# A change to a kernel

A Trainium2 kernel in raw Bass. Each change is traced through the code before it is run; then its result is given, and at the end why.

## The inputs

From the reference program:

~~~python
kernel_name = 'mk_xattn_ffn_d1_seqx_r8_f1d4cc'
~~~

The reference program's inputs, by name, type and shape:

~~~text
x: float32 [16, 64, 512]
ctx_4096: float32 [16, 64, 512]
fside_Bx32xSxS2_0: float32 [16, 32, 64, 64]
mask_BxSxS2_bk0: bool [16, 64, 64]
L0_xattn_Wq: float32 [512, 4096]
L0_xattn_Wk: float32 [512, 4096]
L0_xattn_Wv: float32 [512, 4096]
L0_xattn_Wo: float32 [4096, 512]
L0_ffn_base_W: float32 [512, 512]
L0_ffn_base_b: float32 [512]
L0_ffn_router_W: float32 [15, 512]
L0_ffn_router_b: float32 [15]
L0_ffn_A: float32 [8, 16, 512]
L0_ffn_B: float32 [8, 512, 16]
L0_ffn_expert_map: int32 [15]
~~~

## The kernel

This version passes the check below. Parts that the changes do not touch are left out, as marked.

~~~python
from contextlib import ExitStack
import concourse.bass as bass
from concourse import mybir
F32 = mybir.dt.float32
F32R = mybir.dt.float32r
U32 = mybir.dt.uint32
U8 = mybir.dt.uint8
I32 = mybir.dt.int32
ALU = mybir.AluOpType
ACT = mybir.ActivationFunctionType
AX = mybir.AxisListType
P = 128
B, S, D, H, DH = 16, 64, 512, 32, 128
T = B * S
NT = T // P
DC = D // P
HALF = T // 2
NB = B // 2
NP = H // 2
E, R, NR = 8, 16, 15
ER = E * R
ARW = 256
SCALE = float(DH) ** -0.5
LORA_SCALE = 2.0
EPS = 1e-5
NEG = -1e30
SLOT = {1: 0, 2: 1, 6: 2, 7: 3, 5: 4, 3: 5, 4: 6}
PROD = {k: p for p, k in SLOT.items()}
TW = {2: 1, 3: 0, 4: 2, 6: 3}
RAW = {0: (0, 0), 1: (1, 0), 5: (1, 1)}
NV, NK, NQ = 16, 16, 16
NBLK = NV + NK + NQ
NSET = 4 + NK + NQ
Q0 = NV + NK - 1
QA = NV + NK
def is_q(n):
    return n == Q0 or n > QA
def block_of_q(m):
    return QA + m if m else Q0
def wset(n):
    return n // 4 if n < NV else n - 12
def last_of(w):
    return 4 * w + 3 if w < 4 else w + 12
def tokens_of(n):
    return n if n < 4 else (n + 1) % 4
ORDER = [(1, 1), (0, 2), (1, 2), (0, 4), (0, 3), (0, 7), (1, 6), (1, 7), (2, 1), (2, 2), (1, 5), (1, 3), (2, 6),
# ... lines 47 to 52 left out
DONE = {step: i + 1 for i, step in enumerate(ORDER)}
FIRST_TURN = [0, 1, 4, 6, 10, 12, 14, 16]
SECOND_TURN = [2, 3, 5, 7, 11, 13, 15, 17]
AGAIN = (8, 9)
NTURN = 18
SUM_ORDER = [1, 2, 3, 0, 4, 5, 6, 7]
NFW = DC + DC // 2 + 1
NX = 4
NRB = NT // 2
RB = 11
BASE = 16512
def xattn_ffn(nc, x, ctx_in, bias_in, mask_in, Wq, Wk, Wv, Wo, base_W, base_b, router_W, router_b,
# ... lines 65 to 77 left out
    v_hbm = nc.dram_tensor("v_hbm", (H // 4, NT, P, 4 * DH), F32).ap()
    k_hbm = nc.dram_tensor("k_hbm", (H, P, T), F32).ap()
    with ExitStack() as stack:
        def at(name, offset, shape, dt=F32):
            return nc.alloc_sbuf_tensor_at(name, shape, dt, offset=BASE + offset)
        def bank(name):
            return stack.enter_context(nc.psum_tensor(name, [P, 512], F32))
        def sem(name):
            return stack.enter_context(nc.semaphore(name))
# ... lines 87 to 121 left out
        ar = [at("ar_hi", R2, [P, DC, ARW], F32R), at("ar_lo", R2 + 4096, [P, DC, ARW], F32R)]
# ... lines 123 to 136 left out
        b12 = [at("b12_hi", R4 + 16384, [P, 2, HALF], F32R), at("b12_lo", R4 + 20480, [P, 2, HALF], F32R)]
# ... lines 138 to 177 left out
        pG = [pP[0], pP[1], pO[0], pO[1]]
# ... lines 179 to 183 left out
        def x_bank(n):
            return pP[0] if n > QA else (pP[0], pY[0])[n % 2]
        def y_bank(n):
            return pP[1] if n > QA else (pP[1], pY[1])[n % 2]
        def first_turn(j):
            return (pS, pO[0])[j % 2]
        def second_turn(j):
            return (pT_, pO[1])[j % 2]
# ... lines 192 to 210 left out
        b12_h, b12_l, a21_h, a21_l = sem("b12_h"), sem("b12_l"), sem("a21_h"), sem("a21_l")
# ... lines 212 to 228 left out
        def ffn_weight(n, part):
            src = pW[n]
            if n < DC // 2:
                c = 2 * n
                return (ar[part][:, c:c + 2, 0:ER + NR],
                        src[:, :].rearrange("p (c n) -> p c n", c=2)[:, :, 0:ER + NR])
            if n < NFW - 1:
                return fw[part][:, n - DC // 2, :], src[:, :]
            return bt[part][:, :], src[:, :]
        def of_parity(o, slot, i):
            return o[:, slot, :].rearrange("p (t i q) -> p t i q", i=2, q=S)[:, :, i, :]
        def raw_of(w):
            return (wv_raw, HALF) if w < 4 else (wk_raw[w % 2], DH)
        def raw_block(w, r, c):
            raw, width = raw_of(w)
            return raw[:, 2 * r:2 * r + 2, c * width:(c + 1) * width]
        def tw_of(w):
            return twv if w < 4 else twk
        def w_source(w, slot):
            return tw_of(w)[:, TW[slot], :, :] if slot in TW else raw_block(w, *RAW[slot])
        def w_part(w, part):
            return ((wv_hi, wv_lo) if w < 4 else (wk_hi, wk_lo))[part]
        def a_part(j, part):
            return ((co_hi, co_lo) if j < 4 else (xo_hi, xo_lo))[part]
        def tile_cols(j):
            return slice(j % 4 * P, (j % 4 + 1) * P)
        def piece(n, i):
            if is_q(n):
                return q[:, i % 2, i // 2 * HALF:(i // 2 + 1) * HALF]
            return stage[n % 2][i][:, :]
        def wait_piece(eng, n, i):
            if not is_q(n):
                if n >= 2:
                    eng.wait_ge(put[n % 2][i], 16 * (n // 2))
            elif n > QA:
                eng.wait_ge(s_full, 2 * (n - QA) - 1 + i % 2)
        def wait_raw(eng, w, *blocks):
            if w == 0:
                for r, c in blocks:
                    eng.wait_ge(ld_v0[r][c], 16)
            elif w < 4:
                eng.wait_ge(ld_wv, 16 * w)
            else:
                eng.wait_ge(ld_wk[w % 2], 16 * ((w - 4) // 2 + 1))
        def next_set(n):
            return wset(n + 1) if n + 1 < NBLK and wset(n + 1) != wset(n) else None
        def late_set(n):
            return wset(n) if n > 0 and wset(n - 1) != wset(n) else None
        def prep_at(n):
            if 18 <= n < 30 and n % 3 == 0:
                return 4 + (n - 18) // 3
            return None
        @block.sync
        def _(sp):
            def load_wv0(r, c):
                sp.dma_start(raw_block(0, r, c), wv_d[:, 2 * r:2 * r + 2, c * HALF:(c + 1) * HALF]
                             ).then_inc(ld_v0[r][c], 16)
            def load_ctx(t):
                sp.dma_start(ctx[:, t, :], ctx_d[:, t, :]).then_inc(ld_ctx[t], 16)
            def load_wv(w):
                sp.wait_ge(w_lo[5], w)
                sp.wait_ge(tw_made, 4 * w)
                sp.dma_start(wv_raw[:, :, :], wv_d[:, :, 2 * w * HALF:2 * (w + 1) * HALF]).then_inc(ld_wv, 16)
            def load_wk(w):
                if w >= 6:
                    sp.wait_ge(w_lo[5], w - 1)
                    sp.wait_ge(tw_made, 4 * (w - 1))
                n = w + 12
                src, m = (wq_d, max(n - QA, 0)) if is_q(n) else (wk_d, min(n - NV, NK - 1))
                sp.dma_start(wk_raw[w % 2][:, :, :], src[:, :, 2 * m * DH:2 * (m + 1) * DH]
                             ).then_inc(ld_wk[w % 2], 16)
            def load_bias(h):
                for f in range(2):
                    for i in range(2):
                        sp.dma_start(bias[h % 2][64 * f:64 * f + 64, i::2, :], bias_d[f, i, h]
                                     ).then_inc(ld_bias[h % 2], 16)
            def load_wo(i):
                sp.dma_start(wo_raw[:, :, :], wo_d[:, 2 * i:2 * i + 2, :]).then_inc(ld_wo, 16)
            def load_k(i):
                sp.dma_start(k[:, :, :], k_hbm[2 * i:2 * i + 2].rearrange("h p t -> p h t")).then_inc(ld_k, 16)
            def load_v(i):
                sp.dma_start(v[:, :, :], v_hbm[i // 2, :, :, i % 2 * 2 * DH:(i % 2 + 1) * 2 * DH]
                             .rearrange("t p n -> p t n")).then_inc(ld_v, 16)
            def store(n, i, made_):
                sp.wait_ge(made_, n + 1)
                if n < NV:
                    dst = v_hbm[n // 4 * 2 + i % 2, tokens_of(n) + 4 * (i // 2)]
                else:
                    dst = k_hbm[min(n - NV, NK - 1) * 2 + i % 2, :, i // 2 * HALF:(i // 2 + 1) * HALF]
                sp.dma_start(dst, stage[n % 2][i][:, :]).then_inc(put[n % 2][i], 16)
# ... lines 319 to 329 left out
            for n in range(QA):
                if n == Q0:
                    for i in range(4):
                        sp.wait_ge(put[1][i], 16 * (Q0 // 2))
                        sp.wait_ge(put[0][i], 16 * (NV // 2 + 1))
                    load_k(0)
                if 0 < n:
# ... lines 337 to 417 left out
            def rstd_of(n):
                pool.wait_ge(ve_made, n + 1)
                b = n % NX
                nc.gpsimd.tensor_tensor(rstd[:, b:b + 1], ve[:, b:b + 1], mhalf[:, :], ALU.pow).then_inc(rstd_made, 1)
# ... lines 422 to 441 left out
            def add_mask(h):
                pool.wait_ge(ld_bias[h % 2], 64 * (h // 2 + 1))
                b = bias[h % 2]
                nc.gpsimd.tensor_tensor(b[:, :, :], b[:, :, :], madd[:, :, :], ALU.add).then_inc(bias_made, 1)
# ... lines 446 to 473 left out
        def _(act):
            act.wait_ge(made0, 2)
            nc.scalar.activation(warm[:, :], mhalf[:, :], ACT.Exp).then_inc(warmed, 1)
            def copy_p1(n):
                act.wait_ge(prod, DONE[n, 1])
                if n >= 2:
                    act.wait_ge(c11_made, n)
                nc.scalar.copy(c1_s[:, :], x_bank(n)[:, :]).then_inc(c1_made, 1)
            def copy_u(n):
                act.wait_ge(prod, DONE[n, 6])
                if n >= 2:
                    act.wait_ge(c21_made, n - 1)
                nc.scalar.copy(u_s[n % 2][:, :], x_bank(n)[:, :]).then_inc(u_made, 1)
            def copy_v(n):
                act.wait_ge(prod, DONE[n, 5])
                if n >= 1:
                    act.wait_ge(c22_made, n)
                nc.scalar.copy(v_s[:, :], x_bank(n)[:, :]).then_inc(v_made, 1)
            def copy_c12(n):
                act.wait_ge(prod, DONE[n, 3])
                wait_piece(act, n, 1)
                nc.scalar.copy(piece(n, 1), x_bank(n)[:, :]).then_inc(c12_made, 1)
            def higher(w, slot):
                if w >= 1 and w != 4:
                    act.wait_ge(prod, DONE[last_of(w - 1), PROD[slot]])
                if slot in TW:
                    act.wait_ge(tw_made, 4 * w + 1 + TW[slot])
                else:
                    wait_raw(act, w, RAW[slot])
                nc.scalar.copy(w_part(w, 0)[:, slot, :, :], w_source(w, slot)).then_inc(w_hi[slot], 1)
            def first_high(j):
                act.wait_ge(turned, FIRST_TURN[j] + 1)
                nc.scalar.copy(a_part(j, 0)[:, 0:2, :, tile_cols(j)],
                               first_turn(j)[:, :].rearrange("p (k c t) -> p k c t", k=2, c=2)).then_inc(a01_hi, 1)
            def rows_out(j):
                act.wait_ge(turned, AGAIN[1] + 1 if j == 0 else SECOND_TURN[j] + 1)
                if j != 1:
                    act.wait_ge(sum_step, 4 * SUM_ORDER.index(j))
                nc.scalar.copy(low[j // 4][:, :, :], second_turn(j)[:, :].rearrange("p (c t) -> p c t", c=DC)
                               ).then_inc(low_made, 1)
            def last_high(j):
                cols = tile_cols(j)
                act.wait_ge(turned, SECOND_TURN[j] + 1)
                nc.scalar.copy(a_part(j, 0)[:, 6, :, cols],
                               second_turn(j)[:, 2 * P:4 * P].rearrange("p (c t) -> p c t", c=2)).then_inc(a6_hi, 1)
            def sums_high(j):
                act.wait_ge(sum_step, 4 * (SUM_ORDER.index(j) + 1))
                nc.scalar.copy(a_part(j, 0)[:, 2:6, :, tile_cols(j)], sums_a[j // 4][:, :, :, :]).then_inc(as_hi, 1)
            def piece_of_first(i, p, bank_, made_):
                act.wait_ge(prod, DONE[0, p])
                nc.scalar.copy(piece(0, i), bank_[:, :]).then_inc(made_, 1)
            first_high(0)
            higher(0, 0)
            first_high(1)
            higher(0, 1)
            last_high(0)
            act.wait_ge(turned, SECOND_TURN[0] + 1)
            nc.scalar.copy(a21[0][:, :, :], second_turn(0)[:, 0:2 * P].rearrange("p (c t) -> p c t", c=2)
                           ).then_inc(a21_h, 1)
            wait_raw(act, 0, (0, 1))
            nc.scalar.copy(b12[0][:, :, :], raw_block(0, 0, 1)).then_inc(b12_h, 1)
            rows_out(1)
            last_high(1)
            piece_of_first(0, 2, pP[0], c11_made)
            copy_p1(1)
            higher(0, 5)
            sums_high(1)
            piece_of_first(2, 4, pP[1], c21_made)
            higher(0, 3)
            piece_of_first(1, 3, pP[0], c12_made)
            higher(0, 2)
            piece_of_first(3, 7, pP[1], c22_made)
            first_high(2)
            copy_u(1)
            rows_out(2)
            last_high(2)
            higher(0, 4)
            copy_p1(2)
            sums_high(2)
            copy_v(1)
            higher(0, 6)
            copy_c12(1)
            copy_u(2)
            first_high(3)
            rows_out(3)
            last_high(3)
            copy_v(2)
            sums_high(3)
            for n in range(3, QA):
                w, late, j = next_set(n), late_set(n), prep_at(n)
                copy_p1(n)
                if w is not None:
# ... lines 566 to 588 left out
                if w is not None:
                    higher(w, 4)
            def exp(h):
                act.wait_ge(sub_made, h + 1)
                nc.scalar.activation(pr[h % 2][:, :, :], pr[h % 2][:, :, :], ACT.Exp).then_inc(exp_made, 1)
            def turned_p(h):
                act.wait_ge(t_full, h + 1)
                if h >= 2:
                    act.wait_ge(o_full, 2 * (h - 1))
                nc.scalar.copy(pT[h % 2][:, :, :], pT_of[h % 2][:, :].rearrange("p (j q) -> p j q", q=64)
                               ).then_inc(t_made, 1)
            def o_high(h):
                i, s = h // 2, h % 2
                for n in range(2):
                    act.wait_ge(o_full, 2 * h + n + 1)
                    if s == 0 and n == 0 and i >= 1:
                        act.wait_ge(y_full, NT * i)
                    nc.scalar.copy(of_parity(oT[0], s, n), pO_of[s][n][:, :].rearrange("p (t q) -> p t q", q=S)
                                   ).then_inc(o_hi, 1)
            def wo_high(i):
                act.wait_ge(ld_wo, 16 * (i + 1))
                if i >= 2:
                    act.wait_ge(y_full, NT * (i - 1))
                nc.scalar.copy(wo[i % 2][0][:, :, :], wo_raw[:, :, :]).then_inc(wo_h, 1)
            def split_ffn(n):
                act.wait_ge(fw_full, n + 1)
                dst, src = ffn_weight(n, 0)
                if n == NFW - 1:
                    nc.scalar.mul(dst, src, LORA_SCALE).then_inc(fw_hi, 1)
                else:
                    nc.scalar.copy(dst, src).then_inc(fw_hi, 1)
            n, w, late = QA, next_set(QA), late_set(QA)
            copy_p1(n)
            higher(w, 0)
            copy_c12(n - 1)
            higher(late, 5)
            higher(w, 1)
            higher(late, 6)
            copy_u(n)
            higher(w, 2)
            exp(0)
            higher(w, 3)
            copy_v(n)
            higher(w, 4)
            copy_c12(n)
            higher(w, 5)
            exp(1)
            higher(w, 6)
            n, w = QA + 1, next_set(QA + 1)
            copy_p1(n)
            higher(w, 0)
            higher(w, 1)
            copy_u(n)
            higher(w, 2)
            higher(w, 3)
            wo_high(0)
            copy_v(n)
            higher(w, 4)
            copy_c12(n)
            higher(w, 5)
            higher(w, 6)
            def higher_of(w, slot):
                if w is not None:
                    higher(w, slot)
            for i in range(NP - 2):
# ... lines 654 to 660 left out
                copy_p1(n)
                exp(h + 2)
                higher_of(w, 0)
                exp(h + 3)
                higher_of(w, 1)
                copy_u(n)
                higher_of(w, 2)
                higher_of(w, 3)
                copy_v(n)
                higher_of(w, 4)
                wo_high(i + 1)
# ... lines 672 to 674 left out
            h = 2 * (NP - 2)
            turned_p(h)
            turned_p(h + 1)
            o_high(h)
            o_high(h + 1)
            exp(h + 2)
            split_ffn(0)
            split_ffn(1)
            exp(h + 3)
            split_ffn(2)
            split_ffn(3)
            wo_high(NP - 1)
            turned_p(h + 2)
            turned_p(h + 3)
            split_ffn(4)
            split_ffn(5)
            o_high(h + 2)
            o_high(h + 3)
            split_ffn(6)
            for i in range(NT + 1):
                if i < NT:
                    b = i % NX
                    act.wait_ge(shift_made, i + 1)
                    if i >= NX:
                        act.wait_ge(turned, NTURN + i - NX + 1)
                    nc.scalar.activation(xn2[:, b, :], y[:, i, :], ACT.Identity, scale=rstd[:, b:b + 1],
                                         bias=shift[:, b:b + 1]).then_inc(xn2_made, 1)
                if i >= 1:
                    t = i - 1
                    act.wait_ge(turned, NTURN + t + 1)
                    nc.scalar.copy(xT_hi[:, :, t * P:(t + 1) * P],
                                   pTurn[t % 2][:, :].rearrange("p (c t) -> p c t", c=DC)).then_inc(turned_hi, 1)
            for n in range(NT // NRB):
# ... lines 708 to 710 left out
            for t in range(NT):
                act.wait_ge(hwT_full, t + 1)
                nc.scalar.copy(hwT_hi[:, t % 2, :], pTurn[t % 2][:, 0:P]).then_inc(hwT_h, 1)
        @block.vector
        def _(dve):
            def lower(dst, src, hi, done):
                nc.vector.tensor_tensor(dst, src, hi.bitcast(F32), ALU.subtract).then_inc(done, 1)
            def lower_w(w, slot):
                dve.wait_ge(w_hi[slot], w + 1)
                lower(w_part(w, 1)[:, slot, :, :], w_source(w, slot), w_part(w, 0)[:, slot, :, :], w_lo[slot])
            def make_c11(n):
                dve.wait_ge(prod, DONE[n, 2])
                dve.wait_ge(c1_made, n)
                wait_piece(dve, n, 0)
                nc.vector.tensor_tensor(piece(n, 0), y_bank(n)[:, :], c1_s[:, :], ALU.add).then_inc(c11_made, 1)
            def make_c22(n):
                dve.wait_ge(prod, DONE[n, 7])
                dve.wait_ge(v_made, n)
                wait_piece(dve, n, 3)
                nc.vector.tensor_tensor(piece(n, 3), y_bank(n)[:, :], v_s[:, :], ALU.add).then_inc(c22_made, 1)
            def make_c21(n):
                dve.wait_ge(prod, DONE[n, 4])
                wait_piece(dve, n, 2)
                nc.vector.tensor_tensor(piece(n, 2), y_bank(n)[:, :], u_s[n % 2][:, :], ALU.add).then_inc(c21_made, 1)
            def first_low(j):
                cols = tile_cols(j)
                dve.wait_ge(a01_hi, j + 1)
                lower(a_part(j, 1)[:, 0:2, :, cols], first_turn(j)[:, :].rearrange("p (k c t) -> p k c t", k=2, c=2),
                      a_part(j, 0)[:, 0:2, :, cols], a01_lo)
            def last_low(j):
                cols = tile_cols(j)
                dve.wait_ge(a6_hi, j + 1)
                lower(a_part(j, 1)[:, 6, :, cols], second_turn(j)[:, 2 * P:4 * P].rearrange("p (c t) -> p c t", c=2),
                      a_part(j, 0)[:, 6, :, cols], a6_lo)
            def sums_of_a(j):
                low_, s, k = low[j // 4], sums_a[j // 4], SUM_ORDER.index(j)
                one = first_turn(j)[:, :].rearrange("p (k c t) -> p k c t", k=2, c=2)
                dve.wait_ge(low_made, k + 1)
                if k >= 1:
                    dve.wait_ge(as_lo, k)
                nc.vector.tensor_tensor(s[:, 2, :, :], low_[:, 0:2, :], low_[:, 2:4, :], ALU.add).then_inc(sum_step, 1)
                if j >= 3:
                    first_low(j)
                dve.wait_ge(sum_step, 4 * k + 1)
                nc.vector.tensor_tensor(s[:, 0, :, :], s[:, 2, :, :], one[:, 0, :, :], ALU.subtract
                                        ).then_inc(sum_step, 1)
                nc.vector.tensor_tensor(s[:, 1, :, :], one[:, 0, :, :], low_[:, 0:2, :], ALU.subtract
                                        ).then_inc(sum_step, 1)
                dve.wait_ge(sum_step, 4 * k + 2)
                nc.vector.tensor_tensor(s[:, 3, :, :], one[:, 1, :, :], s[:, 0, :, :], ALU.subtract
                                        ).then_inc(sum_step, 1)
                if j >= 1:
                    last_low(j)
            def sums_low(j):
                cols = tile_cols(j)
                dve.wait_ge(as_hi, SUM_ORDER.index(j) + 1)
                lower(a_part(j, 1)[:, 2:6, :, cols], sums_a[j // 4][:, :, :, :], a_part(j, 0)[:, 2:6, :, cols], as_lo)
            def sums(n, t):
                nc.vector.bn_stats(st[:, n % NX, :], y[:, t, :]).then_inc(ln_step, 1)
            def aggregate(n):
                nc.vector.bn_aggr(mv[:, n % NX, :], st[:, n % NX, :]).then_inc(ln_step, 1)
            def plus_eps(n):
                b = n % NX
                nc.vector.tensor_scalar(ve[:, b:b + 1], mv[:, b, 1:2], EPS, None, ALU.add
                                        ).then_inc(ve_made, 1)
            def moments(n):
                dve.wait_ge(ln_step, 2 * n + 1)
                aggregate(n)
            def add_eps(n):
                dve.wait_ge(ln_step, 2 * n + 2)
                plus_eps(n)
            def moments_of_x(n):
                for m, t in ((2 * n, n), (2 * n + 1, n + 4)):
                    dve.wait_ge(ld_x[t], 16)
                    sums(m, t)
                for m in (2 * n, 2 * n + 1):
                    dve.wait_ge(ln_step, 4 * n + m - 2 * n + 1)
                    aggregate(m)
                for m in (2 * n, 2 * n + 1):
                    dve.wait_ge(ln_step, 4 * n + m - 2 * n + 3)
                    plus_eps(m)
            def normalise(n):
                for m, t in ((2 * n, n), (2 * n + 1, n + 4)):
                    b = m % NX
                    dve.wait_ge(rstd_made, m + 1)
                    if m >= NX:
                        dve.wait_ge(turned, 10 + m - NX + 1)
                    nc.vector.tensor_scalar(xn[:, b, :], y[:, t, :], mv[:, b, 0:1], rstd[:, b:b + 1],
                                            ALU.subtract, ALU.mult).then_inc(xn_made, 1)
            def first_t3():
                for rc in ((0, 1), (1, 1)):
                    dve.wait_ge(ld_v0[rc[0]][rc[1]], 16)
                nc.vector.tensor_tensor(twv[:, 0, :, :], raw_block(0, 1, 1), raw_block(0, 0, 1), ALU.subtract
                                        ).then_inc(tw_made, 1)
            def first_t2():
                dve.wait_ge(tw_made, 1)
                nc.vector.tensor_tensor(twv[:, 1, :, :], twv[:, 0, :, :], raw_block(0, 0, 0), ALU.add
                                        ).then_inc(tw_made, 1)
            def first_t1():
                nc.vector.tensor_tensor(twv[:, 2, :, :], raw_block(0, 0, 1), raw_block(0, 0, 0), ALU.subtract
                                        ).then_inc(tw_made, 1)
            def first_t4():
                dve.wait_ge(tw_made, 2)
                nc.vector.tensor_tensor(twv[:, 3, :, :], raw_block(0, 1, 0), twv[:, 1, :, :], ALU.subtract
                                        ).then_inc(tw_made, 1)
            lower_w(0, 0)
            first_low(0)
            first_low(1)
            lower_w(0, 1)
            dve.wait_ge(a21_h, 1)
            last_low(0)
            lower(a21[1][:, :, :], second_turn(0)[:, 0:2 * P].rearrange("p (c t) -> p c t", c=2), a21[0][:, :, :],
                  a21_l)
            dve.wait_ge(b12_h, 1)
            lower(b12[1][:, :, :], raw_block(0, 0, 1), b12[0][:, :, :], b12_l)
            sums_of_a(1)
            lower_w(0, 5)
            sums_low(1)
            first_t3()
            first_t2()
            lower_w(0, 3)
            lower_w(0, 2)
            make_c11(1)
            first_low(2)
            first_t1()
            first_t4()
            lower_w(0, 4)
            sums_of_a(2)
            make_c11(2)
            sums_low(2)
            lower_w(0, 6)
            make_c22(1)
            sums_of_a(3)
            make_c21(1)
            make_c22(2)
            sums_low(3)
            for n in range(3, QA):
                w, late, j = next_set(n), late_set(n), prep_at(n)
                if w is not None:
                    lower_w(w, 0)
                if late is not None:
                    lower_w(late, 5)
                make_c11(n)
                if w is not None:
                    lower_w(w, 1)
                make_c21(n - 1)
                if late is not None:
                    lower_w(late, 6)
                if j is not None:
                    sums_of_a(j)
                if w is not None:
                    lower_w(w, 2)
                    lower_w(w, 3)
                if j is not None:
                    sums_low(j)
                if n == 5:
                    sums_of_a(0)
                make_c22(n)
                if n == 5:
                    sums_low(0)
# ... lines 871 to 879 left out
                if 17 <= n < 29 and n % 3 == 2:
                    normalise((n - 17) // 3)
            def split_ffn(n):
                dve.wait_ge(fw_hi, n + 1)
                dst, src = ffn_weight(n, 1)
                hi, _ = ffn_weight(n, 0)
                if n == NFW - 1:
                    nc.vector.scalar_tensor_tensor(out=dst, in0=src, scalar=LORA_SCALE, in1=hi.bitcast(F32),
                                                   op0=ALU.mult, op1=ALU.subtract).then_inc(fw_lo, 1)
                else:
                    lower(dst, src, hi, fw_lo)
            last_pair = NP - 1
            def add_tile(pair, t):
                if pair < 0:
                    return
                dve.wait_ge(y_full, pair * NT + (t + 1))
                src = pL[t % 4] if pair == last_pair else pY[t % 2]
                nc.vector.tensor_tensor(y[:, t, :], y[:, t, :], src[:, :], ALU.add).then_inc(y_added, 1)
            def biased(h):
                dve.wait_ge(s_full, h + 1)
                dve.wait_ge(bias_made, h + 1)
                if h >= 2:
                    dve.wait_ge(t_full, h - 1)
                nc.vector.scalar_tensor_tensor(out=pr[h % 2][:, :, :],
                                               in0=pY[h % 2][:, :].rearrange("p (b k) -> p b k", k=S),
                                               scalar=SCALE, in1=bias[h % 2][:, :, :], op0=ALU.mult,
                                               op1=ALU.add).then_inc(s_read, 1)
            def largest(h):
                dve.wait_ge(s_read, h + 1)
                nc.vector.tensor_reduce(mx[h % 2][:, :], pr[h % 2][:, :, :], AX.X, ALU.max).then_inc(sm_step, 1)
            def less_max(h):
                dve.wait_ge(sm_step, 8 * (h // 2) + h % 2 + 1)
                nc.vector.tensor_tensor(pr[h % 2][:, :, :], pr[h % 2][:, :, :],
                                        mx[h % 2][:, :].unsqueeze(2).to_broadcast([P, NB, S]),
                                        ALU.subtract).then_inc(sub_made, 1)
            def add_up(h):
                c = 8 * (h // 2) + 3 * (h % 2) + 2
                dve.wait_ge(exp_made, h + 1)
                nc.vector.tensor_reduce(sm[h % 2][:, :], pr[h % 2][:, :, :], AX.X, ALU.add).then_inc(sm_step, 1)
                dve.wait_ge(sm_step, c + 1)
                nc.vector.reciprocal(rs[h % 2][:, :], sm[h % 2][:, :]).then_inc(sm_step, 1)
                dve.wait_ge(sm_step, c + 2)
                nc.vector.tensor_tensor(rs[h % 2][:, :], rs[h % 2][:, :], some[:, :], ALU.mult).then_inc(sm_step, 1)
            def weights(h):
                dve.wait_ge(sm_step, 8 * (h // 2) + 3 * (h % 2) + 5)
                nc.vector.tensor_tensor(pr[h % 2][:, :, :], pr[h % 2][:, :, :],
                                        rs[h % 2][:, :].unsqueeze(2).to_broadcast([P, NB, S]),
                                        ALU.mult).then_inc(p_made, 1)
            def o_low(h, n):
                s = h % 2
                dve.wait_ge(o_hi, 2 * h + n + 1)
                lower(of_parity(oT[1], s, n), pO_of[s][n][:, :].rearrange("p (t q) -> p t q", q=S),
                      of_parity(oT[0], s, n), o_lo)
            def lower_wo(i):
                dve.wait_ge(wo_h, i + 1)
                hi, lo = wo[i % 2]
                lower(lo[:, :, :], wo_raw[:, :, :], hi[:, :, :], wo_l)
            def lower_of(w, slot):
                if w is not None:
                    lower_w(w, slot)
            n, w, late = QA, next_set(QA), late_set(QA)
            lower_w(w, 0)
            lower_w(late, 5)
            make_c11(n)
            lower_w(w, 1)
            make_c21(n - 1)
            lower_w(late, 6)
            biased(0)
            lower_w(w, 2)
            largest(0)
            biased(1)
            less_max(0)
            largest(1)
            lower_w(w, 3)
            less_max(1)
            make_c22(n)
            lower_w(w, 4)
            add_up(0)
            lower_w(w, 5)
            make_c21(n)
            n, w2 = QA + 1, next_set(QA + 1)
            weights(0)
            lower_w(w, 6)
            lower_w(w2, 0)
            make_c11(n)
            add_up(1)
            lower_w(w2, 1)
            weights(1)
            lower_w(w2, 2)
            lower_w(w2, 3)
            make_c22(n)
            lower_w(w2, 4)
            lower_wo(0)
            lower_w(w2, 5)
            make_c21(n)
            lower_w(w2, 6)
            for i in range(NP - 2):
# ... lines 977 to 987 left out
                o_low(h + 1, 0)
                make_c11(n)
                o_low(h + 1, 1)
                lower_of(w, 0)
                add_up(h + 2)
                weights(h + 2)
                add_up(h + 3)
# ... lines 995 to 1028 left out
            biased(h + 3)
            split_ffn(0)
            largest(h + 3)
            add_tile(i, 0)
            split_ffn(1)
            less_max(h + 3)
            add_tile(i, 1)
            add_up(h + 2)
            add_tile(i, 2)
            weights(h + 2)
            add_tile(i, 3)
            add_up(h + 3)
            split_ffn(2)
            add_tile(i, 4)
            weights(h + 3)
            split_ffn(3)
            add_tile(i, 5)
            add_tile(i, 6)
            add_tile(i, 7)
            lower_wo(NP - 1)
            o_low(h + 2, 0)
            o_low(h + 2, 1)
            split_ffn(4)
            split_ffn(5)
            o_low(h + 3, 0)
            o_low(h + 3, 1)
            split_ffn(6)
            dve.wait_ge(sel_made, E)
            for part in range(2):
                ins = nc.vector.memset(ar[part][:, :, ER + NR:ARW].bitcast(U32), 0)
            ins.then_inc(sel_made, 1)
            def chain(ins, n):
                ins.then_inc(r_step, 1)
                dve.wait_ge(r_step, n + 1)
            def two(bank_):
                return bank_[:, :].rearrange("p (t n) -> p t n", t=2)
            def keep(k):
                n = k * RB
                tiles = slice(k * NRB, (k + 1) * NRB)
                dve.wait_ge(g_full, (k + 1) * NRB)
                for i in (2 * k, 2 * k + 1):
                    ins = nc.vector.tensor_tensor(lg[:, 2 * i:2 * i + 2, :], two(pG[i])[:, :, ER:ER + NR],
                                                  rb[:, :].unsqueeze(1).to_broadcast([P, 2, NR]), ALU.add)
                    chain(ins, n + i - 2 * k)
# ... lines 1073 to 1120 left out
            def lower_hw(t):
                dve.wait_ge(hwT_h, t + 1)
                lower(hwT_lo[:, t % 2, :], pTurn[t % 2][:, 0:P], hwT_hi[:, t % 2, :], hwT_l)
            def plus_bb(t):
                nc.vector.tensor_tensor(y[:, t, :], y[:, t, :], bb[:, :], ALU.add).then_inc(yb_made, 1)
# ... lines 1126 to 1142 left out
        def _(pe):
            def product(bank_, pairs, first=True, last=True, read_between=False):
                terms = [(a[i], b[j]) for a, b in pairs for i, j in ((0, 0), (1, 0), (0, 1))]
                for n, (a, b) in enumerate(terms):
                    mm = nc.tensor.matmul(bank_, a, b, start=first and n == 0, stop=last and n == len(terms) - 1,
                                          skip_group_check=read_between)
                return mm
            def of_slots(j, slot, w):
                cols, hi, lo = tile_cols(j), w_part(w, 0), w_part(w, 1)
                return [((co_hi[:, slot, c, cols], co_lo[:, slot, c, cols]), (hi[:, slot, c, :], lo[:, slot, c, :]))
                        for c in range(2)]
            def times(n, p):
                w, slot = wset(n), SLOT[p]
                pe.wait_ge(w_lo[slot], w + 1)
                if n < 4 or n in (7, Q0):
                    j = 7 if n == Q0 else n % 7
                    if 2 <= slot <= 5:
                        pe.wait_ge(as_lo, SUM_ORDER.index(j) + 1)
                    else:
                        pe.wait_ge(a6_lo if slot == 6 else a01_lo, j + 1)
                if p in (1, 2):
                    before = n - 1 if n > QA else n - 2
                    if n == 2:
                        pe.wait_ge(c12_made if p == 1 else c22_made, 1)
                    elif before >= 0:
                        pe.wait_ge(c12_made if p == 1 else c21_made, before + 1)
                else:
                    pe.wait_ge({6: c1_made, 7: c11_made, 5: u_made, 3: v_made, 4: c22_made}[p],
                               n + 1 if p in (7, 4) else n)
                hi, lo = w_part(w, 0), w_part(w, 1)
                if n < NV:
                    pairs = of_slots(tokens_of(n), slot, w)
                else:
                    ah, al = (xo_hi, xo_lo) if is_q(n) else (co_hi, co_lo)
                    pairs = [((hi[:, slot, c, :], lo[:, slot, c, :]), (ah[:, slot, c, :], al[:, slot, c, :]))
                             for c in range(2)]
                dst = (x_bank if p in (1, 6, 5, 3) else y_bank)(n)
                product(dst[:, :], pairs, first=p in (1, 2, 7), last=p in (2, 3, 4), read_between=True).then_inc(prod, 1)
            def turn(src, dst):
                for c in range(DC):
                    mm = nc.tensor.transpose(dst[:, c * P:(c + 1) * P], src[:, c * P:(c + 1) * P], ident[:, :])
                mm.then_inc(turned, 1)
            def turn_ctx(t, dst):
                pe.wait_ge(ld_ctx[t], 16)
                turn(ctx[:, t, :], dst)
            def turn_pair(j):
# ... lines 1189 to 1198 left out
                else:
# ... lines 1200 to 1202 left out
                    turn(xn[:, (m + 1) % NX, :], second_turn(j))
            def warm_up(count):
                for _ in range(count):
                    nc.tensor.transpose(pY[1][:, 0:P], ident[:, :], ident[:, :])
            pe.wait_ge(made, 1)
            cols0 = tile_cols(0)
            a21_b12 = [((a21[0][:, c, :], a21[1][:, c, :]), (b12[0][:, c, :], b12[1][:, c, :])) for c in range(2)]
            a11_b12 = [((co_hi[:, 0, c, cols0], co_lo[:, 0, c, cols0]), (b12[0][:, c, :], b12[1][:, c, :]))
                       for c in range(2)]
            a21_b11 = [((a21[0][:, c, :], a21[1][:, c, :]), (wv_hi[:, 0, c, :], wv_lo[:, 0, c, :])) for c in range(2)]
            a22_b21 = [((co_hi[:, 6, c, cols0], co_lo[:, 6, c, cols0]), (wv_hi[:, 1, c, :], wv_lo[:, 1, c, :]))
                       for c in range(2)]
            a12_b22 = [((co_hi[:, 1, c, cols0], co_lo[:, 1, c, cols0]), (wv_hi[:, 5, c, :], wv_lo[:, 5, c, :]))
                       for c in range(2)]
            a22_b22 = [((co_hi[:, 6, c, cols0], co_lo[:, 6, c, cols0]), (wv_hi[:, 5, c, :], wv_lo[:, 5, c, :]))
                       for c in range(2)]
            warm_up(8)
            turn_ctx(0, first_turn(0))
            warm_up(4)
            turn_ctx(1, first_turn(1))
            warm_up(8)
            pe.wait_ge(w_lo[0], 1)
            pe.wait_ge(a01_lo, 1)
            product(pP[0][:, :], of_slots(0, 0, 0), last=False)
            times(1, 1)
            turn_ctx(4, second_turn(0))
            pe.wait_ge(w_lo[1], 1)
            product(pP[0][:, :], of_slots(0, 1, 0), first=False).then_inc(prod, 1)
            times(1, 2)
            turn_ctx(5, second_turn(1))
            pe.wait_ge(a21_l, 1)
            product(pP[1][:, :], a21_b11, last=False)
            pe.wait_ge(a6_lo, 1)
            product(pP[1][:, :], a22_b21, first=False).then_inc(prod, 1)
            pe.wait_ge(c11_made, 1)
            pe.wait_ge(b12_l, 1)
            product(pP[0][:, :], a11_b12, last=False)
            pe.wait_ge(w_lo[5], 1)
            product(pP[0][:, :], a12_b22, first=False).then_inc(prod, 1)
            pe.wait_ge(c21_made, 1)
            product(pP[1][:, :], a21_b12, last=False)
            product(pP[1][:, :], a22_b22, first=False).then_inc(prod, 1)
            turn_pair(2)
            times(1, 6)
# ... lines 1247 to 1271 left out
            def scores(h):
                m, s = h // 2, h % 2
                n = block_of_q(m)
                if s == 0:
                    pe.wait_ge(ld_k, 16 * (m + 1))
                pe.wait_ge(c12_made if s else c11_made, n + 1)
                if m == 0:
                    pe.wait_ge(c21_made if s else c12_made, Q0 + 1)
                elif m == 1:
                    pe.wait_ge(s_read, s + 1)
                else:
                    pe.wait_ge(y_added, NT * (m - 1) - 1 + s)
                for blk in range(NB):
                    if blk == NB // 2:
                        pe.wait_ge(c22_made if s else c21_made, n + 1)
                    for half in range(2):
                        b = 4 * (blk // 2) + 2 * half + blk % 2
                        mm = nc.tensor.matmul(pY[s][64 * half:64 * half + 64, blk * S:(blk + 1) * S],
                                              q[:, s, b * S:(b + 1) * S], k[:, s, b * S:(b + 1) * S],
                                              start=True, stop=True)
                mm.then_inc(s_full, 1)
            def turn_p(h):
                pe.wait_ge(p_made, h + 1)
                if h >= 2:
                    pe.wait_ge(o_lo, 4 * (h // 2))
                for j in range(NB // 2):
                    mm = nc.tensor.transpose(pT_of[h % 2][:, j * P:(j + 1) * P],
                                             pr[h % 2][:, 2 * j:2 * j + 2, :].rearrange("p a k -> p (a k)"), ident[:, :])
                mm.then_inc(t_full, 1)
            def times_v(h):
                s = h % 2
                if s == 0:
                    pe.wait_ge(ld_v, 16 * (h // 2 + 1))
                    pe.wait_ge(t_made, h + 1)
                else:
                    pe.wait_ge(t_made, h + 1)
                for t in range(NT):
                    for d in range(2):
                        for i in range(2):
                            rows = slice(64 * i, 64 * i + 64)
                            mm = nc.tensor.matmul(pO_of[s][i][64 * d:64 * d + 64, t * S:(t + 1) * S],
                                                  v[rows, t, s * DH + 64 * d:s * DH + 64 * d + 64],
                                                  pT[s][rows, t, :], start=True, stop=True)
                            if t == NT - 1 and d == 1:
                                mm.then_inc(o_full, 1)
            def times_wo(pair, t, heads=(0, 1)):
                if pair < last_pair:
                    if t == 0:
                        pe.wait_ge(wo_l, pair + 1)
                        pe.wait_ge(o_lo, 4 * (pair + 1))
                    if t < 2:
                        pe.wait_ge(s_read, 2 * pair + 3 + t)
                    else:
                        pe.wait_ge(y_added, pair * NT + t - 1)
                dst = pL[t % 4] if pair == last_pair else pY[t % 2]
                cols = slice(t * P, (t + 1) * P)
                o, w = oT, wo[pair % 2]
                mm = product(dst[:, :], [((o[0][:, i, cols], o[1][:, i, cols]), (w[0][:, i, :], w[1][:, i, :]))
                                         for i in heads], first=heads[0] == 0, last=heads[-1] == 1)
                if heads[-1] == 1:
                    mm.then_inc(y_full, 1)
            def ffn_weights(n):
                dst = pW[n]
                if n == 0:
                    pe.wait_ge(ld_a, 32)
                    pe.wait_ge(c12_made, NBLK)
                    pe.wait_ge(c21_made, NBLK)
                elif n == DC // 2:
                    pe.wait_ge(ld_ffn, 16 * (1 + DC))
                if n >= 2:
                    pe.wait_ge(fw_lo, n - 1)
                if n < DC // 2:
                    for i in range(2):
                        c = 2 * n + i
                        nc.tensor.transpose(dst[:, i * ARW:i * ARW + ER], a_raw[:, c * P:(c + 1) * P],
                                            ident[:, :])
                        mm = nc.tensor.transpose(dst[:, i * ARW + ER:i * ARW + ER + NR],
                                                 r_raw[:, c * P:(c + 1) * P], ident[0:NR, 0:NR])
                elif n < NFW - 1:
                    d = n - DC // 2
                    for o in range(DC):
                        mm = nc.tensor.transpose(dst[:, o * P:(o + 1) * P], bw_raw[:, o, d * P:(d + 1) * P],
                                                 ident[:, :])
                else:
                    for o in range(DC):
                        mm = nc.tensor.transpose(dst[:, o * P:(o + 1) * P], b_raw[:, o, :], ident[:, :])
                mm.then_inc(fw_full, 1)
            n = QA
            times(n, 1)
            times(n - 1, 3)
            times(n, 2)
            times(n - 1, 4)
            times(n, 6)
            scores(0)
            scores(1)
            for p in (7, 5, 3, 4):
                times(n, p)
            for p in (1, 2, 6, 7, 5, 3, 4):
                times(n + 1, p)
            for i in range(NP - 2):
                n = QA + 2 + i
                h = 2 * i
                turn_p(h)
                turn_p(h + 1)
                scores(h + 2)
                scores(h + 3)
                times_v(h)
                times_v(h + 1)
                for p in (1, 2, 6, 7):
# ... lines 1381 to 1396 left out
            scores(h + 2)
            times_v(h)
            times_v(h + 1)
            scores(h + 3)
            ffn_weights(0)
            ffn_weights(1)
            for t in range(4):
                times_wo(i, t)
            ffn_weights(2)
            ffn_weights(3)
            for t in range(4, NT):
                times_wo(i, t)
            turn_p(h + 2)
            turn_p(h + 3)
            ffn_weights(4)
            ffn_weights(5)
            times_v(h + 2)
            times_v(h + 3)
            ffn_weights(6)
            def turn_last(t):
                pe.wait_ge(xn2_made, t + 1)
                if t >= 2:
                    pe.wait_ge(turned_lo, t - 1)
                turn(xn2[:, t % NX, :], pTurn[t % 2])
            def xt_parts(t):
                cols = slice(t * P, (t + 1) * P)
                return [(xT_hi[:, c, cols], xT_lo[:, c, cols]) for c in range(DC)]
            def h_and_logits(t):
                pe.wait_ge(turned_lo, t + 1)
                if t == 0:
                    pe.wait_ge(fw_lo, NFW)
                    pe.wait_ge(sel_made, E + 1)
                product(pG[t // 2][:, t % 2 * ARW:(t % 2 + 1) * ARW],
                        [(xt, (ar[0][:, c, :], ar[1][:, c, :])) for c, xt in enumerate(xt_parts(t))]
                        ).then_inc(g_full, 1)
            def base(t):
                if t >= 4:
                    pe.wait_ge(out_made, t - 3)
                elif t >= 2:
                    pe.wait_ge(hw_made, NRB)
                product(pF[t % 4][:, :], [(xt, (fw[0][:, c, :], fw[1][:, c, :])) for c, xt in enumerate(xt_parts(t))],
                        last=False)
            def turn_hw(t):
                pe.wait_ge(hw_made, t + 1)
                if t >= 2:
                    pe.wait_ge(hwT_l, t - 1)
                nc.tensor.transpose(pTurn[t % 2][:, 0:P], hw[:, t, :], ident[:, :]).then_inc(hwT_full, 1)
            def lora(t):
                pe.wait_ge(hwT_l, t + 1)
                product(pF[t % 4][:, :], [((hwT_hi[:, t % 2, :], hwT_lo[:, t % 2, :]), (bt[0][:, :], bt[1][:, :]))],
                        first=False).then_inc(f_full, 1)
            pe.wait_ge(wo_l, last_pair + 1)
# ... lines 1449 to 1481 left out
_INS = ["x", "ctx_4096", "fside_Bx32xSxS2_0", "mask_BxSxS2_bk0", "L0_xattn_Wq", "L0_xattn_Wk", "L0_xattn_Wv",
        "L0_xattn_Wo", "L0_ffn_base_W", "L0_ffn_base_b", "L0_ffn_router_W", "L0_ffn_router_b", "L0_ffn_A",
        "L0_ffn_B", "L0_ffn_expert_map"]
def kernel(**inputs):
# ... lines 1486 to 1491 left out
    for name in _INS:
        a = _np.ascontiguousarray(inputs[name])
        arrays[f"in_{name}"] = a
        args.append(nc.dram_tensor(f"in_{name}", a.shape, _mybir.dt.from_np(a.dtype), kind="ExternalInput").ap())
    out = nc.dram_tensor("out_0", (B, S, D), _mybir.dt.float32, kind="ExternalOutput").ap()
# ... lines 1497 to 1500 left out
~~~

## The check

Each version is built for the chip and then run in the instruction-level simulator with its race detector on. The run must end, and the outputs must be finite and agree with the reference within bounds. A version can fail by a data race, a semaphore race, a deadlock, NaN or inf, wrong values, a read of memory that it has not written, or a refusal by the build. The simulator fills memory that was never written with NaN and refuses most reads of bytes that still belong to an earlier tile.

## Change 1, to the kernel above

~~~diff
--- before.py
+++ after.py
@@ -20,6 +20,7 @@
 E, R, NR = 8, 16, 15
 ER = E * R
 ARW = 256
+GW = 144
 SCALE = float(DH) ** -0.5
 LORA_SCALE = 2.0
 EPS = 1e-5
@@ -526,22 +527,22 @@
             higher(0, 0)
             first_high(1)
             higher(0, 1)
+            wait_raw(act, 0, (0, 1))
+            nc.scalar.copy(b12[0][:, :, :], raw_block(0, 0, 1)).then_inc(b12_h, 1)
+            higher(0, 5)
             last_high(0)
             act.wait_ge(turned, SECOND_TURN[0] + 1)
             nc.scalar.copy(a21[0][:, :, :], second_turn(0)[:, 0:2 * P].rearrange("p (c t) -> p c t", c=2)
                            ).then_inc(a21_h, 1)
-            wait_raw(act, 0, (0, 1))
-            nc.scalar.copy(b12[0][:, :, :], raw_block(0, 0, 1)).then_inc(b12_h, 1)
             rows_out(1)
             last_high(1)
             piece_of_first(0, 2, pP[0], c11_made)
             copy_p1(1)
-            higher(0, 5)
+            higher(0, 3)
             sums_high(1)
             piece_of_first(2, 4, pP[1], c21_made)
-            higher(0, 3)
+            higher(0, 2)
             piece_of_first(1, 3, pP[0], c12_made)
-            higher(0, 2)
             piece_of_first(3, 7, pP[1], c22_made)
             first_high(2)
             copy_u(1)
@@ -549,8 +550,8 @@
             last_high(2)
             higher(0, 4)
             copy_p1(2)
+            copy_v(1)
             sums_high(2)
-            copy_v(1)
             higher(0, 6)
             copy_c12(1)
             copy_u(2)
@@ -626,10 +627,10 @@
             higher(late, 6)
             copy_u(n)
             higher(w, 2)
-            exp(0)
             higher(w, 3)
             copy_v(n)
             higher(w, 4)
+            exp(0)
             copy_c12(n)
             higher(w, 5)
             exp(1)
@@ -684,13 +685,13 @@
             split_ffn(2)
             split_ffn(3)
             wo_high(NP - 1)
+            split_ffn(4)
             turned_p(h + 2)
             turned_p(h + 3)
-            split_ffn(4)
             split_ffn(5)
+            split_ffn(6)
             o_high(h + 2)
             o_high(h + 3)
-            split_ffn(6)
             for i in range(NT + 1):
                 if i < NT:
                     b = i % NX
@@ -813,22 +814,22 @@
                 dve.wait_ge(tw_made, 2)
                 nc.vector.tensor_tensor(twv[:, 3, :, :], raw_block(0, 1, 0), twv[:, 1, :, :], ALU.subtract
                                         ).then_inc(tw_made, 1)
+            first_low(0)
             lower_w(0, 0)
-            first_low(0)
             first_low(1)
             lower_w(0, 1)
+            dve.wait_ge(b12_h, 1)
+            lower(b12[1][:, :, :], raw_block(0, 0, 1), b12[0][:, :, :], b12_l)
+            first_t3()
             dve.wait_ge(a21_h, 1)
             last_low(0)
             lower(a21[1][:, :, :], second_turn(0)[:, 0:2 * P].rearrange("p (c t) -> p c t", c=2), a21[0][:, :, :],
                   a21_l)
-            dve.wait_ge(b12_h, 1)
-            lower(b12[1][:, :, :], raw_block(0, 0, 1), b12[0][:, :, :], b12_l)
+            first_t2()
+            lower_w(0, 5)
             sums_of_a(1)
-            lower_w(0, 5)
+            lower_w(0, 3)
             sums_low(1)
-            first_t3()
-            first_t2()
-            lower_w(0, 3)
             lower_w(0, 2)
             make_c11(1)
             first_low(2)
@@ -846,11 +847,14 @@
             sums_low(3)
             for n in range(3, QA):
                 w, late, j = next_set(n), late_set(n), prep_at(n)
+                if n < NV:
+                    make_c11(n)
                 if w is not None:
                     lower_w(w, 0)
                 if late is not None:
                     lower_w(late, 5)
-                make_c11(n)
+                if n >= NV:
+                    make_c11(n)
                 if w is not None:
                     lower_w(w, 1)
                 make_c21(n - 1)
@@ -944,22 +948,22 @@
             lower_w(w, 1)
             make_c21(n - 1)
             lower_w(late, 6)
+            lower_w(w, 2)
+            lower_w(w, 3)
             biased(0)
-            lower_w(w, 2)
+            make_c22(n)
             largest(0)
             biased(1)
             less_max(0)
             largest(1)
-            lower_w(w, 3)
             less_max(1)
-            make_c22(n)
             lower_w(w, 4)
-            add_up(0)
             lower_w(w, 5)
             make_c21(n)
             n, w2 = QA + 1, next_set(QA + 1)
+            add_up(0)
+            lower_w(w, 6)
             weights(0)
-            lower_w(w, 6)
             lower_w(w2, 0)
             make_c11(n)
             add_up(1)
@@ -1044,14 +1048,14 @@
             split_ffn(3)
             add_tile(i, 5)
             add_tile(i, 6)
+            split_ffn(4)
             add_tile(i, 7)
             lower_wo(NP - 1)
             o_low(h + 2, 0)
             o_low(h + 2, 1)
-            split_ffn(4)
-            split_ffn(5)
             o_low(h + 3, 0)
             o_low(h + 3, 1)
+            split_ffn(5)
             split_ffn(6)
             dve.wait_ge(sel_made, E)
             for part in range(2):
@@ -1218,9 +1222,8 @@
                        for c in range(2)]
             warm_up(8)
             turn_ctx(0, first_turn(0))
-            warm_up(4)
+            warm_up(14)
             turn_ctx(1, first_turn(1))
-            warm_up(8)
             pe.wait_ge(w_lo[0], 1)
             pe.wait_ge(a01_lo, 1)
             product(pP[0][:, :], of_slots(0, 0, 0), last=False)
@@ -1361,11 +1364,12 @@
             times(n - 1, 3)
             times(n, 2)
             times(n - 1, 4)
-            times(n, 6)
+            for p in (6, 7, 5):
+                times(n, p)
             scores(0)
             scores(1)
-            for p in (7, 5, 3, 4):
-                times(n, p)
+            times(n, 3)
+            times(n, 4)
             for p in (1, 2, 6, 7, 5, 3, 4):
                 times(n + 1, p)
             for i in range(NP - 2):
@@ -1406,13 +1410,14 @@
             ffn_weights(3)
             for t in range(4, NT):
                 times_wo(i, t)
+                if t == 5:
+                    ffn_weights(4)
             turn_p(h + 2)
             turn_p(h + 3)
-            ffn_weights(4)
             ffn_weights(5)
+            ffn_weights(6)
             times_v(h + 2)
             times_v(h + 3)
-            ffn_weights(6)
             def turn_last(t):
                 pe.wait_ge(xn2_made, t + 1)
                 if t >= 2:
@@ -1426,8 +1431,8 @@
                 if t == 0:
                     pe.wait_ge(fw_lo, NFW)
                     pe.wait_ge(sel_made, E + 1)
-                product(pG[t // 2][:, t % 2 * ARW:(t % 2 + 1) * ARW],
-                        [(xt, (ar[0][:, c, :], ar[1][:, c, :])) for c, xt in enumerate(xt_parts(t))]
+                product(pG[t // 2][:, t % 2 * ARW:t % 2 * ARW + GW],
+                        [(xt, (ar[0][:, c, 0:GW], ar[1][:, c, 0:GW])) for c, xt in enumerate(xt_parts(t))]
                         ).then_inc(g_full, 1)
             def base(t):
                 if t >= 4:
~~~

### Trace

**Step 1: hunks in order.**
1. Constant `GW = 144`.
2. ACT prologue: the `b12` copy and `higher(0, 5)` move ahead of `last_high(0)`; `higher(0, 3)` and `higher(0, 2)` move up.
3. ACT: `copy_v(1)` goes before `sums_high(2)`.
4. ACT at block 32: `exp(0)` goes after `higher(w, 4)`.
5. ACT tail: `split_ffn(4)` goes before `turned_p`, and `split_ffn(6)` before `o_high`.
6. DVE prologue: `first_low(0)`, `b12` low, `first_t3`, `first_t2` and `lower_w(0, 3)` move.
7. DVE loop: `make_c11(n)` leads for n < 16.
8. DVE at block 32: `lower_w(w, 2)`, `lower_w(w, 3)`, `make_c22`, `add_up(0)` and `lower_w(w, 6)` move.
9. DVE tail: `split_ffn(4)` moves up; `split_ffn(5)` follows `o_low(h + 3, ...)`.
10. PE: warm-ups become 8 + 14, all before `turn_ctx(1)`.
11. PE: products 7 and 5 of block 32 precede `scores(0)` and `scores(1)`.
12. PE: `ffn_weights(4)` follows Wo tile 5; `ffn_weights(5)` and `ffn_weights(6)` precede `times_v`.
13. PE: the logits matmul is 144 columns wide.

**Step 2: width 144.** Does a reader need columns at or past 144? ER = 8*16 = 128 and NR = 15, so the real columns are 0..142. The printed part of `keep` reads `ER:ER + NR`, which is 128..142. Operand column 143 comes from the memset of `ER + NR:ARW`, and `sel_made, E + 1` is awaited. The outputs are columns 0..143 and 256..399 of one bank, within 512. For odd t, `start=True` clears the bank's bits, but the even tile's group is already finished, and its data stays. `g_full` is awaited for four tiles, which covers two whole banks, before the first reads. Part of `keep` is left out.

**Step 3: prologue, ACT against DVE.** Is there a cycle? ACT issues a01 high 0, w0, a01 high 1, w1, b12, w5, a6, a21. DVE waits for a01 0, w0, a01 1, w1, `b12_h`, the raw blocks for `first_t3`, then `a21_h`. Each signal is produced no later in ACT's order than DVE needs it. `a21_h` still precedes `last_low(0)`, so ACT's and DVE's reads of `pT_` do not overlap.

**Step 4: raw data.** `first_t2` reads raw block (0,0) with no load wait of its own. `lower_w(0, 0)` already waited for `w_hi[0]`, which ACT increments after its wait on `ld_v0[0][0]`. `first_t4` likewise follows `lower_w(0, 1)`. Can `load_wv(1)` overwrite too early? It needs `w_lo[5] >= 1` and `tw_made >= 4`. The b12 low copy precedes both on DVE, and its wait on `b12_h` covers ACT's read.

**Step 5: tw waits.** `higher(0, 3)` needs `tw_made >= 1` and `higher(0, 2)` needs 2. Both come from DVE before `sums_of_a(1)`, which needs only `rows_out(1)` and `last_high(1)`. DVE then reaches `lower_w(0, 3)`; ACT issues that high part before `sums_high(1)`, so `sums_low(1)` follows. `piece_of_first(2, 4)` waits for product 4, which needs `a21_l` and `a6_lo`, both issued early by DVE.

**Step 6: `copy_v(1)` before `sums_high(2)`.** It needs DONE[1,5] = 11. The products before it are (2,1) and (2,2), using `c12_made >= 1`, `c22_made >= 1` and `a01_lo >= 3`. Product (1,5) needs `u_made >= 1` and `w_lo[4] >= 1`. DVE runs `lower_w(0, 4)` before `sums_of_a(2)`. `as_lo >= 2` is first needed by (2,6), number 13. The turns among these products are partly left out; the printed waits form no cycle.

**Step 7: `make_c11` in the loop.** At n = 3 it waits for (3,2) and `copy_p1(3)`. The lowered slot 0 of set 1 is first needed by (4,1). At n = 4, `lower_w(1, 5)` serves (4,3), a later trip. At n = 15, set 4 serves block 16. `copy_p1(n)` needs `c11_made >= n`, given by the previous trip. Nothing moved behind `make_c11` feeds it in the printed dependencies; the middle of ORDER is left out.

**Step 8: block 32 on PE.** `prod` order stays 1, (31,3), 2, (31,4), 6, 7, 5, 3, 4, so the DONE numbers hold. Product (32,7) needs `c11_made >= 33`, from `make_c11(32)` before `biased(0)`. Product (32,5) needs `u_made >= 32`, from `copy_u(32)`, which no longer has `exp(0)` near it. Banks are `pP[0]` and `pP[1]`; scores use `pY` and wait for `c12_made` and `c21_made` >= 32. The second halves wait for `c21_made` and `c22_made` >= 32, already satisfiable.

**Step 9: block 32 on ACT and DVE.** `make_c22(32)` needs (32,7) and `copy_v(32)`. The latter needs (32,5) and lies ahead of `exp(0)`. DVE's `lower_w(w, 3)` needs ACT's high after (32,7), which is now before the scores. Would the old PE order have hung `biased(0)` here? The accompanying PE move removes that question. `exp(0)` needs `less_max(0)`, which is free of `exp`. `lower_w(w, 4)` needs a copy placed before `exp(0)`. Then (32,4) gets `c22_made = 33`, and `make_c21(32)` follows.

**Step 10: softmax counts.** `largest(0)` and `largest(1)` give `sm_step` 1 and 2. `add_up(0)` gives 3, 4, 5, and `weights(0)` waits for 5. `add_up(1)` gives 6, 7, 8. The inserted `lower_w(w, 6)` does not touch that semaphore; its high part waits for (32,4) after `exp(1)`, which needs `less_max(1)`.

**Step 11: FFN tail.** PE's `ffn_weights(4)` waits for `fw_lo >= 3`, from `split_ffn(2)`, before `add_tile(i, 4)`. Tile 6 needs additions through tile 4, and tile 7 those through tile 5. DVE's early `split_ffn(4)` needs `fw_hi = 5`: ACT gives it after `wo_high(NP - 1)`, before waiting for the turned probabilities. `ffn_weights(5)` needs 4 and `ffn_weights(6)` needs 5, both before any `o_low(h + 2)`. ACT's splits 5 and 6 can therefore end before `o_high`, and DVE then handles the four `o_low` and splits 5 and 6. No cycle appears.

**Step 12: tail aliases.** Do `pW`, `pL`, `fw` or `bt` alias a bank or region whose old guard was ACT's `o_high(h + 3)`, or DVE's old order of split 5? Their declarations and the last-pair PE waits are left out. The visible `fw_lo >= n - 1` protects two alternating staging banks, and logits wait for `fw_lo = 7`. No printed access conflicts.

**Step 13: warm-ups.** The 14 transposes write `pY[1]` before `times(1, 2)` starts there on the same PE queue. They carry no increment, and no one reads them. The Trainium skill's TensorE page states that MATMULs complete in program order.

**Step 14: weighing.** No certain fault emerges. The riskiest visible new access is products 7 and 5 before the scores, closed by `make_c11(n)` and `copy_u(n)` standing before their score-dependent neighbours. The residual risk is a data race in the tail through an unprinted alias. The forecast is a pass.

Verdict before the run: it passes the check (chance of passing: 80 in 100).

### Result

The version passed the check. It also gave the right result on a Trainium2 chip.

## Why change 1 passed

A near version deadlocked:

~~~text
DeadlockException: Deadlock detected!
simulate(): machine quiescent with 10 timeline(s) still parked — deadlock:
  Core 0: PE is stuck at I-11215 (EventSemaphore, just before kernel.py:1150): fw_lo (Sem209) is 6 and must be >= 7. Everything found on this core that adds to it has run; DVE I-5304 (TensorScalarPtr, kernel.py:891) is the last in program order.
  Core 0: DVE is stuck at I-5376 (TensorTensor, kernel.py:718): turned_hi (Sem154) is 3 and must be >= 4. ACT I-3123 (TensorCopy, kernel.py:706) would add 1, but ACT is stuck at it; 4 more instructions would add to it.
[cut]
~~~

From that version to this one:

~~~diff
--- before.py
+++ after.py
@@ -1056,4 +1056,5 @@
             o_low(h + 3, 0)
             o_low(h + 3, 1)
+            split_ffn(5)
             split_ffn(6)
             dve.wait_ge(sel_made, E)
~~~

The place that the near version breaks is the DVE tail, where `split_ffn(4)` moves up and `split_ffn(5)` moves down past the last `o_low` calls. `NFW = DC + DC // 2 + 1` is 4 + 2 + 1 = 7, and `h_and_logits(0)` waits for `fw_lo` to reach 7. Each DVE `split_ffn` call adds 1. Numbers 0 to 4 give 5; `split_ffn(5)` and `split_ffn(6)` give 6 and 7.

The near version lacks only `split_ffn(5)`. Every earlier wait still passes: `ffn_weights(6)` needs `fw_lo` 5, which calls 0 to 4 supply, and `split_ffn(6)` waits on ACT's `fw_hi`. The total stops at 6, and the message says so: `fw_lo (Sem209) is 6 and must be >= 7`, with everything that adds to it already run. The last adder, DVE I-5304, is a TensorScalarPtr, which fits the `scalar_tensor_tensor` of `split_ffn(6)`. DVE's stall on `turned_hi`, and ACT's stall at the copy that would add to it, likely follow from PE stopping before further turns.

The deciding rule comes from the code and the message: a threshold of 7 needs all seven calls. Here all seven remain, and `split_ffn(5)` is also the call that writes the low part of its weight slice. The early call 4 is fed by ACT's own moved `split_ffn(4)`, and `ffn_weights(4)` needs only `fw_lo` 3.

The trace in hindsight. The forecast was right. Step 11 decided it: it checked the waits at 3, 4 and 5 and placed splits 5 and 6 after the four `o_low` calls. Step 12 cited the logits wait for `fw_lo = 7`. Neither added up the seven calls, the count the near run turns on, and step 14 named the block 32 products as the riskiest access instead. Step 12's "two alternating staging banks" is a guess, since the layout of `pW` is left out; steps 2, 6 and 7 lean in part on left-out lines of `keep`, the turns and ORDER. The pass settles the doubt about tail aliases for this version in the simulator's race check.

To carry over. When indexed calls that each increment one semaphore are moved between places, list every index after the move and compare the total with the final wait, because intermediate waits can all pass with one call missing.
